# Sharing of the three turn banks between row-score matmuls and value accumulators: the `turns` schedule and the place of the row scores in the TensorE slot

A Trainium2 kernel in raw Bass, reviewed for correctness before it was run.

## The reference

~~~python
import numpy as np
import jax
import jax.numpy as jnp
def _softmax(x, axis=-1):
    return jax.nn.softmax(x, axis=axis)
def _gelu(x):
    return jax.nn.gelu(x, approximate=True)
def _silu(x):
    return jax.nn.silu(x)
def _sigmoid(x):
    return jax.nn.sigmoid(x)
def _layernorm(x, axis=-1, eps=1e-5):
    m = jnp.mean(x, axis=axis, keepdims=True)
    v = jnp.var(x, axis=axis, keepdims=True)
    return (x - m) / jnp.sqrt(v + eps)
def _scatter_add(tgt, idx, src, axis=0):
    return tgt.at[idx].add(src)
def _segment_sum(src, seg, n):
    return jax.ops.segment_sum(src, seg, n)
kernel_name = 'mk_conv_preact_d1_conv_nchw512_4d1f68'
def setup_inputs(seed: int = 0):
    np.random.seed(seed)
    _w = jnp.asarray
    def _rec_inputs():
        import jax
        import jax.numpy as jnp
        _gk = jax.random.key(seed)
        x = 7.22e-05 + 1 * jax.random.normal(jax.random.fold_in(_gk, 1), (16, 512, 32, 32), jnp.float32)
        return x
    x = _rec_inputs()
    def _L0_conv_setup():
        import jax, jax.numpy as jnp
        import numpy as np
        NUM_HEADS = 8
        HEAD_SIZE = 64
        N_EMBED = 512
        key = jax.random.key(seed)
        ks = jax.random.split(key, 6)
        B, C, H, W = (16, N_EMBED, 32, 32)
        x = jax.random.normal(ks[0], (B, C, H, W), dtype=jnp.float32)
        s = 1.0 / np.sqrt(N_EMBED)
        Wq = jax.random.normal(ks[1], (NUM_HEADS, N_EMBED, HEAD_SIZE), dtype=jnp.float32) * s
        Wk = jax.random.normal(ks[2], (NUM_HEADS, N_EMBED, HEAD_SIZE), dtype=jnp.float32) * s
        Wv = jax.random.normal(ks[3], (NUM_HEADS, N_EMBED, HEAD_SIZE), dtype=jnp.float32) * s
        Wproj = jax.random.normal(ks[4], (NUM_HEADS * HEAD_SIZE, N_EMBED), dtype=jnp.float32) * s
        bproj = jax.random.normal(ks[5], (N_EMBED,), dtype=jnp.float32) * 0.01
        return {'x': x, 'Wq': Wq, 'Wk': Wk, 'Wv': Wv, 'Wproj': Wproj, 'bproj': bproj}
    _L0_conv_all = _L0_conv_setup()
    _L0_conv_in = {k: v for k, v in _L0_conv_all.items() if k in ('Wq', 'Wk', 'Wv', 'Wproj', 'bproj', )}
    del _L0_conv_all
    return {
        "x": x,
        "L0_conv_Wq": _L0_conv_in["Wq"],
        "L0_conv_Wk": _L0_conv_in["Wk"],
        "L0_conv_Wv": _L0_conv_in["Wv"],
        "L0_conv_Wproj": _L0_conv_in["Wproj"],
        "L0_conv_bproj": _L0_conv_in["bproj"],
    }
def reference(x, L0_conv_Wq, L0_conv_Wk, L0_conv_Wv, L0_conv_Wproj, L0_conv_bproj):
    import jax
    import jax.numpy as jnp
    def _L0_conv_ref(x, Wq, Wk, Wv, Wproj, bproj):
        import jax, jax.numpy as jnp
        import numpy as np
        NUM_HEADS = 8
        HEAD_SIZE = 64
        N_EMBED = 512
        B, C, H, W = x.shape
        T = H * W
        xs = jnp.reshape(x, (B, T, C))
        q = jnp.einsum('btc,hcd->bhtd', xs, Wq)
        k = jnp.einsum('btc,hcd->bhtd', xs, Wk)
        v = jnp.einsum('btc,hcd->bhtd', xs, Wv)
        scale = 1.0 / jnp.sqrt(jnp.asarray(HEAD_SIZE, dtype=x.dtype))
        scores = jnp.einsum('bhtd,bhsd->bhts', q, k) * scale
        att = jax.nn.softmax(scores, axis=-1)
        out = jnp.einsum('bhts,bhsd->bhtd', att, v)
        out = jnp.transpose(out, (0, 2, 1, 3)).reshape(B, T, -1)
        out = out @ Wproj + bproj
        return jnp.reshape(out, (B, C, H, W))
    def _gn(v, G=32, eps=1e-5):
        B_, C_, H_, W_ = v.shape
        g = v.reshape(B_, G, C_ // G, H_, W_)
        m = jnp.mean(g, axis=(2, 3, 4), keepdims=True)
        s = jnp.var(g, axis=(2, 3, 4), keepdims=True)
        return ((g - m) / jnp.sqrt(s + eps)).reshape(v.shape)
    def _ln_c(v, eps=1e-6):
        m = jnp.mean(v, axis=1, keepdims=True)
        s = jnp.var(v, axis=1, keepdims=True)
        return (v - m) / jnp.sqrt(s + eps)
    def _ln_t(v, eps=1e-5):
        m = jnp.mean(v, axis=-1, keepdims=True)
        s = jnp.var(v, axis=-1, keepdims=True)
        return (v - m) / jnp.sqrt(s + eps)
    def _to_tokens(v):
        B_, C_, H_, W_ = v.shape
        return v.reshape(B_, C_, H_ * W_).transpose(0, 2, 1)
    def _from_tokens(t, like):
        B_, C_, H_, W_ = like.shape
        return t.transpose(0, 2, 1).reshape(B_, C_, H_, W_)
    x = x + _L0_conv_ref(_gn(x), L0_conv_Wq, L0_conv_Wk, L0_conv_Wv, L0_conv_Wproj, L0_conv_bproj)
    return x
_drawn_inputs = setup_inputs
def setup_inputs(seed=0):
    import zlib
    import numpy as np
    out = dict(_drawn_inputs(seed))
    spreads = {}
    factors = {'L0_conv_bproj': 5.544}
    for name, (base, spread) in spreads.items():
        noise = np.random.default_rng([zlib.crc32(name.encode()), seed]).standard_normal(out[name].shape)
        drawn = base * np.exp(spread * noise) if base else spread * noise
        out[name] = jnp.asarray(drawn.astype(out[name].dtype))
    for name, factor in factors.items():
        out[name] = (out[name] * factor).astype(out[name].dtype)
    return out
~~~

## The kernel before

This version deadlocked:

~~~text
DeadlockException: Deadlock detected!
simulate(): machine quiescent with 17 timeline(s) still parked — deadlock:
  core 0 I-3123: parked on DeviceAcquire { device: Engine { engine: PE, component: WAIT_STAGE }, role: OTHER, parts: DeviceParts { mask: 65535, mode: 0 } }
  core 0 I-3123: parked on SemWait { wait: SyncWait { sync_type: semaphore, id: 145, ant_name: Some("rows_used"), wait_mode: sem_ge_reg, wait_value: None, wait_reg: Some("PE_tmp_3120") }, receive_overhead_ns: 29 }
  core 0 I-3125: parked on DeviceAcquire { device: Engine { engine: PE, component: WAIT_STAGE }, role: OTHER, parts: DeviceParts { mask: 65535, mode: 0 } }
  core 0 I-413: parked on SemWait { wait: SyncWait { sync_type: semaphore, id: 141, ant_name: Some("taken0"), wait_mode: sem_ge_reg, wait_value: None, wait_reg: Some("SP_tmp_410") }, receive_overhead_ns: 0 }
  core 0 I-6265: parked on SemWait { wait: SyncWait { sync_type: semaphore, id: 150, ant_name: Some("pv_done"), wait_mode: sem_ge_reg, wait_value: None, wait_reg: Some("Activation_tmp_6212") }, receive_overhead_ns: 8 }
  core 0 I-6267: parked on DeviceAcquire { device: Engine { engine: Activation, component: WAIT_STAGE }, role: OTHER, parts: DeviceParts { mask: 65535, mode: 0 } }
  core 0 I-6268: parked on DeviceAcquire { device: Engine { engine: Activation, component: WAIT_STAGE }, role: OTHER, parts: DeviceParts { mask: 65535, mode: 0 } }
[cut]
~~~

Parts that the change does not touch are left out, as marked.

~~~python
from contextlib import ExitStack
import concourse.bass as bass
from concourse import mybir
F32 = mybir.dt.float32
F32R = mybir.dt.float32r
ALU = mybir.AluOpType
ACT = mybir.ActivationFunctionType
AX = mybir.AxisListType
P = 128
GROUPS = 32
EPS = 1e-5
ST, TURN, WB = 0, 3, 6
CHUNKS = {"qk": 4, "qn": 4, "v": 4, "xt": 4, "proj": 4, "mean": 1, "var": 1, "mt": 1}
RES = 3
BLOCKS = 16
AHEAD = 3
POOL_BLOCKS = (1, 4, 5, 6, 7, 8, 9, 11, 12, 13, 15)
VALUE_BANK = (0, 1, 2, 0, 1, 2, 0, 1, 2, 0, 1, 2, 0, 1, 2, 1)
WORK = {
    "plain": ((1, "mt", 1, 0, 1), (10, "mt", 0, 0, 1), (10, "qn", 0, 0, 3), (12, "qn", 1, 0, 3),
        (12, "qn", 0, 3, 4), (13, "qn", 1, 3, 4)),
    "values": ((1, "mt", 1, 0, 1), (3, "v", 0, 0, 4), (6, "v", 1, 0, 4), (10, "mt", 0, 0, 1),
        (11, "qn", 0, 0, 3), (11, "qn", 1, 0, 2), (12, "qn", 0, 3, 4), (13, "qn", 1, 2, 4)),
    "norm": ((1, "mt", 1, 0, 1), (6, "mean", 0, 0, 1), (9, "var", 0, 0, 1), (10, "mt", 0, 0, 1),
        (11, "qn", 0, 0, 2), (12, "qn", 0, 2, 4), (12, "qn", 1, 0, 2), (13, "qn", 1, 2, 4)),
    "tokens": ((0, "xt", 0, 0, 4), (1, "mt", 1, 0, 1), (2, "xt", 1, 0, 4), (3, "xt", 2, 0, 4),
        (5, "xt", 3, 0, 4), (9, "mean", 1, 0, 1), (10, "mt", 0, 0, 1), (11, "var", 1, 0, 1),
        (14, "xt", 4, 0, 4)),
    "next": ((0, "mt", 1, 0, 1), (1, "xt", 5, 0, 4), (2, "xt", 6, 0, 4), (3, "xt", 7, 0, 4),
        (4, "qk", 0, 0, 4), (5, "qk", 1, 0, 4), (6, "v", 0, 0, 4), (7, "v", 1, 0, 4), (9, "v", 2, 0, 4),
        (10, "v", 3, 0, 4), (11, "mt", 0, 0, 1), (12, "qn", 0, 0, 4), (13, "qn", 1, 0, 4)),
    "proj": ((1, "mt", 1, 0, 1), (3, "proj", 0, 0, 4), (4, "proj", 1, 0, 4), (5, "proj", 2, 0, 4),
        (6, "proj", 3, 0, 4), (8, "proj", 4, 0, 4), (9, "mt", 0, 0, 1), (10, "proj", 5, 0, 4),
        (11, "proj", 6, 0, 4), (12, "qn", 0, 0, 4), (13, "qn", 1, 0, 4), (14, "proj", 7, 0, 4)),
}
MAXIMA = {
    "plain": (0, 0, 2, 1, 1, 1, 2, 0, 1, 2, 1, 2, 1, 1, 1, 0),
    "values": (0, 0, 2, 1, 2, 0, 2, 0, 1, 1, 2, 2, 1, 0, 2, 0),
    "norm": (0, 2, 0, 1, 1, 1, 2, 1, 0, 1, 1, 2, 1, 1, 2, 0),
    "tokens": (0, 1, 1, 1, 1, 1, 1, 1, 1, 2, 1, 2, 1, 2, 0, 0),
    "next": (0, 0, 0, 0, 0, 0, 0, 2, 2, 2, 2, 2, 2, 2, 2, 0),
    "proj": (0, 1, 1, 1, 2, 0, 1, 2, 1, 2, 1, 1, 1, 1, 1, 0),
}
STAT_SLOTS = ((1, 2, 3, 3), (5, 6, 7, 8))
MEAN_SLOTS = (5, 8)
NORM_SLOTS = ((12, 12, 14, 15), (13, 13, 14, 15))
DEN_SLOTS = (9, 1)
INV_SLOTS = (10, 3)
ROWS_SLOTS = (12, 6)
OUT_SLOTS = (15, 7)
FIRST = {
    "plain": ((0, 8), (), (0, 7, 14)),
    "values": ((0, 8), (), ()),
    "norm": ((0, 8), (), ()),
    "tokens": ((0, 8), (15,), (8,)),
    "next": ((0, 8), (), (6, 13, 14)),
    "proj": ((0, 8), (), ()),
}
def step_kind(h, has_next, proj):
    if proj:
        return "proj"
    if h in (1, 2):
        return "values"
    if not has_next:
        return "plain"
    return {3: "norm", 6: "tokens", 7: "next"}.get(h, "plain")
def fillers(h, has_next, proj):
    slots = [[] for _ in range(BLOCKS)]
    for slot, kind, a, lo, hi in WORK[step_kind(h, has_next, proj)]:
        if kind == "v" and h in (1, 2):
            a += 4 + 2 * (h - 1)
        if not has_next and (h >= 6 and kind == "qn" or h == 7 and (kind, a) == ("mt", 0)):
            continue
        slots[slot].append((kind, a, lo, hi))
    return slots
def max_blocks(h, has_next, proj):
    if h == 7 and not has_next:
        return (0,) * BLOCKS
    return MAXIMA[step_kind(h, has_next, proj)]
def turns(h, per_slot, first):
    value = VALUE_BANK[2 * h]
    user = [None, None, None]
    row_turn, value_turn = [], []
    age = {b: -1 for b in range(3)}
    user[VALUE_BANK[2 * h - 1]] = ("value", -1)
    clock = 0
    for i in range(BLOCKS):
        tc, t = divmod(i, 8)
        for part in (("rows", "value") if i in first else ("value", "rows")):
            clock += 1
            if part == "value" and t == 0:
                value = VALUE_BANK[2 * h + tc]
                value_turn.append(user[value])
                user[value] = ("value", tc)
                age[value] = clock + 100
                if tc:
                    age[VALUE_BANK[2 * h]] = clock
            if part == "rows":
                for _ in range(per_slot[i]):
                    clock += 1
                    closed = {VALUE_BANK[2 * h + tc]}
                    if t == 0 and i in first:
                        closed.add(VALUE_BANK[2 * h + tc - 1])
                    bank = min((b for b in range(3) if b not in closed), key=lambda b: age[b])
                    row_turn.append((bank, user[bank]))
                    user[bank] = ("row", len(row_turn) - 1)
                    age[bank] = clock
    return row_turn, value_turn
PROJ_SLOTS = tuple(slot for slot, kind, *_ in WORK["proj"] if kind == "proj")
class Plan:
    def __init__(self, batches):
        self.prologue = [("mean", 0), ("var", 0)] + [("xt", t) for t in range(4)]
        self.prologue += [("mean", 1), ("var", 1)] + [("xt", t) for t in range(4, 8)]
        self.prologue += [("qk", 0), ("qk", 1), ("qn", 0), ("qn", 1), ("v", 0), ("v", 1), ("mt", 0), ("v", 2), ("v", 3)]
        self.place = {("start", 0, e): n for n, e in enumerate(self.prologue)}
        n = len(self.prologue)
        self.steps = {}
        for section, ks in (("first", [0]), ("body", range(1, 9)), ("last", range(1, 8))):
            if section == "last":
                n = body_start + self.per_batch * (batches - 1)
            if section == "body":
                body_start = n
            for k in ks:
                has_next = section != "last"
                slots = fillers(k % 8, has_next, k == 8)
                assert not slots[BLOCKS - 1]
                ends = []
                for s, slot in enumerate(slots):
                    for kind, a, lo, hi in slot:
                        if lo == 0:
                            assert len(ends) < 2 or ends[-2] < s
                            ends.append(BLOCKS)
                        if hi == CHUNKS[kind]:
                            ends[-1] = s
                self.steps[section, k] = slots
                for s in slots:
                    for kind, a, lo, hi in s:
                        if lo == 0:
                            self.place[section, k, (kind, a)] = n
                            n += 1
            if section == "body":
                self.per_batch = n - body_start
        for t in range(8):
            self.place["last", 8, ("proj", t)] = n + t
        assert self.per_batch % 2 == 0
class Step:
    def __init__(self, eng, it, section, k, plan, last_batch, bases):
        self.eng, self.it, self.section, self.k = eng, it, section, k
        self.plan, self.bases = plan, bases
        self.h = k % 8
        self.has_next = section != "last"
        self.slots = plan.steps.get((section, k))
        self.first = FIRST[step_kind(self.h, self.has_next, section == "body" and k == 8)]
        self.looped = section == "body"
        self.row_turn, self.value_turn = turns(
            self.h, max_blocks(self.h, self.has_next, self.looped and k == 8), self.first[0])
    def at(self, per_batch, const):
        if not self.looped:
            return per_batch * self.it + const
        if per_batch not in self.bases:
            self.bases[per_batch] = self.eng.snap(self.it * per_batch)
        return self.bases[per_batch] + const
    def heads(self, per_head, ahead=0, more=0):
        return self.at(8 * per_head, per_head * (self.k + ahead) + more)
    def batches(self, per_batch, more):
        return self.at(per_batch, more)
    def bank(self, kind, arg, back=0):
        n = self.plan.place[self.section, self.k - back, (kind, arg)]
        per = self.plan.per_batch
        if self.looped:
            return n % 2, self.at(per // 2, n // 2)
        return n % 2, n // 2
    def done(self, slot):
        pieces = self.slots[slot - 1] if slot else []
        return [(kind, a) for kind, a, lo, hi in pieces if hi == CHUNKS[kind]]
def attention_block(nc, x, Wq, Wk, Wv, Wproj, bproj, out):
    B, C, H_, W_ = x.shape
    T = H_ * W_
    NH, _, D = Wq.shape
    CH = C // P
    TT = T // P
    TC = T // 512
    SCALE = D ** -0.5
    PER_GROUP = T // GROUPS
    assert (C, T, NH, D, CH, TT, TC) == (512, 1024, 8, 64, 4, 8, 2)
    plan = Plan(B)
    xv = x.rearrange("b c h w -> b (c h w)").rearrange("b (k p c) -> b p k c", p=P, c=C)
    ov = out.rearrange("b c h w -> b (c h w)").rearrange("b (k p c) -> b p k c", p=P, c=C)
    inv_dram = nc.dram_tensor("inv_dram", (1, 512), F32).ap()
    with ExitStack() as ctx:
        def sb(name, shape, dt=F32):
            return ctx.enter_context(nc.sbuf_tensor(name, shape, dt))
        def sem(name):
            return ctx.enter_context(nc.semaphore(name))
        wqk_h = sb("wqk_h", [P, CH, NH, P], F32R)
        wqk_l = sb("wqk_l", [P, CH, NH, P], F32R)
        wv_h = sb("wv_h", [P, CH, C], F32R)
        wv_l = sb("wv_l", [P, CH, C], F32R)
        wp = sb("wp", [P, CH, C])
        bias = sb("bias", [P, C])
        ident = sb("ident", [P, P])
        group_avg = sb("group_avg", [P, P])
        xh = sb("xh", [P, CH, T], F32R)
        xl = sb("xl", [P, CH, T], F32R)
        VW = 2 * D + 1
        vh = sb("vh", [P, TT, NH // 2, VW], F32R)
        vl = sb("vl", [P, TT, NH // 2, VW], F32R)
        q_hh = sb("q_hh", [P, 2, T], F32R)
        q_lm = sb("q_lm", [P, 2, T], F32R)
        k_hl = sb("k_hl", [P, 2, T], F32R)
        k_h1 = sb("k_h1", [P, 2, T], F32R)
# ... lines 212 to 233 left out
        ps = [ctx.enter_context(nc.psum_tensor(f"bank{n}", [P, 512], F32)) for n in range(8)]
# ... lines 235 to 276 left out
        res_bias = sem("res_bias")
        per_pool = len(POOL_BLOCKS)
        per_dve = BLOCKS - per_pool
        def lo_wait(eng, s, i):
            ahead, i = divmod(i, BLOCKS)
            if i in POOL_BLOCKS:
                eng.wait_ge(prob_l_pool, s.heads(per_pool, ahead, POOL_BLOCKS.index(i) + 1))
            else:
                n = sum(j not in POOL_BLOCKS for j in range(i + 1))
                eng.wait_ge(prob_l_ready, s.heads(per_dve, ahead, n))
        def entry_taken(eng, s, kind, a, back=0):
# ... lines 288 to 292 left out
        def tile_count(s, t, credit=16):
            r = t % RES
            return s.batches(16 * len(range(r, TT, RES)), credit + 16 * (t // RES + 1))
        def rows(h):
            return (slice(0, D), D) if h % 2 == 0 else (slice(D, P), D - 1)
        def turn_free(eng, s, user):
            if user is None:
                eng.wait_ge(rows_used, s.heads(BLOCKS, 1))
            elif user[0] == "row":
                eng.wait_ge(rows_used, s.heads(BLOCKS, 1, user[1] + 1))
            elif not (s.section == "first" and user[1] < 0):
                eng.wait_ge(acc_ready, s.heads(2, 0, user[1] + 1))
        def run(eng, step):
            step(Step(eng, 0, "first", 0, plan, B, None))
            with eng.Fori(0, B - 1) as it:
                bases = {}
# ... lines 309 to 318 left out
        def _(sp):
# ... lines 320 to 353 left out
            def den_to_square(s, ahead, tc):
                sp.wait_ge(acc_ready, s.heads(2, ahead, tc + 1))
                r = rows(s.h + ahead)[1]
                sp.dma_start(den[:, :], acc[r:r + 1, tc, :]).then_inc(den_in, 16)
            def inv_to_rows(s, ahead, tc):
                sp.wait_ge(inv_ready, s.heads(2, ahead, tc + 1))
                sp.dma_start(inv_dram[0:1, :].rearrange("a (p f) -> (a p) f", p=32), inv[:, :]).then_inc(inv_out, 16)
                sp.wait_ge(inv_out, s.heads(32, ahead, 16 * (tc + 1)))
                sp.dma_start(inv_b[rows(s.h + ahead)[0], :],
                             inv_dram[0, :].partition_broadcast(D)).then_inc(inv_in, 16)
            def residual(s, t, b):
# ... lines 365 to 369 left out
            def step(s):
                first = s.section == "first"
                for i in range(BLOCKS):
                    if i == DEN_SLOTS[1] and not first:
                        den_to_square(s, -1, 1)
                    for kind, a in s.done(i):
# ... lines 376 to 380 left out
                        if kind == "qn":
                            twice(a, s.k % 2, s.heads(2, 2, a + 1))
                    if i == ROWS_SLOTS[1] and not first:
                        inv_to_rows(s, -1, 1)
                    if i == DEN_SLOTS[0]:
                        den_to_square(s, 0, 0)
                    if i == ROWS_SLOTS[0]:
                        inv_to_rows(s, 0, 0)
                    if s.h == 2 and i == 8 and s.has_next:
                        sp.wait_ge(xt_done, s.batches(8, 8))
                        for t in range(4):
# ... lines 392 to 417 left out
        def _(pe):
            def split_product(bank, cols, pairs, start, stop):
                n = len(pairs)
                for j, (w, m) in enumerate(pairs):
                    last = nc.tensor.matmul(ps[bank][:, cols], w, m, start=start and j == 0,
                                            stop=stop and j == n - 1)
                return last
            def entry(kind, a, lo, hi, bank, before, head, wait):
                w = ps[WB + bank]
                if lo == 0 and before is not None:
                    pe.wait_ge(taken[bank], before)
                wait()
# ... lines 430 to 473 left out
            def row_scores(slot, j, turn):
                t, half = divmod(j, 2)
                nc.tensor.matmul(ps[TURN + turn][:, :], q_hh[:, slot, t * P:(t + 1) * P],
                                 k_hl[:, slot, half * 512:(half + 1) * 512], start=True, stop=True).then_inc(rows_ready, 1)
            nothing = lambda: None
            n = 0
            def start_entry(kind, a, h=0, wait=nothing):
                pos = plan.place["start", 0, (kind, a)]
                before = pos // 2 if pos >= 2 else None
                entry(kind, a, 0, 4 if kind in ("qk", "qn", "v", "xt") else 1, pos % 2, before, h, wait)
            pe.wait_ge(consts, 9)
            for half in range(2):
                start_entry("mean", half, wait=lambda: pe.wait_ge(stat_done, 11 * half + 8))
                start_entry("var", half, wait=lambda: start_taken(pe, "mean", half))
                for t in range(4 * half, 4 * half + 4):
                    start_entry("xt", t, wait=lambda: pe.wait_ge(xn_ready, t + 1))
            pe.wait_ge(w_hi, 1)
            pe.wait_ge(w_lo, 1)
            for tc in range(2):
                for t in range(4 * tc + 2, 4 * tc + 4):
                    start_taken(pe, "xt", t)
                start_entry("qk", tc)
            for tc in range(2):
                start_entry("qn", tc, 1)
            pe.wait_ge(w_hi, 2)
            pe.wait_ge(w_lo, 2)
            start_entry("v", 0)
            start_entry("v", 1)
            for tc in range(2):
                start_taken(pe, "qk", tc)
                pe.wait_ge(qk_twice[0][tc], 32)
            for j in range(BLOCKS):
                if j >= 2:
                    pe.wait_ge(rows_used, j - 1)
                row_scores(0, j, j % 2)
                if j == 9:
                    start_entry("mt", 0, wait=lambda: pe.wait_ge(nmax_ready, 1))
            start_entry("v", 2)
            start_entry("v", 3)
            scores(0, 0, 0, lambda: pe.wait_ge(mrow_in[0], 16))
            scores(0, 1, 1, nothing)
            scores(0, 2, 2, nothing)
            pe.wait_ge(v_cols, 2)
            pe.wait_ge(wp_in, 16)
            def other_work(s, i):
                for kind, a, lo, hi in s.slots[i]:
                    bk, before = s.bank(kind, a)
                    def wait():
                        if kind == "xt":
                            pe.wait_ge(xn_ready, s.batches(8, 8 + a + 1))
                        if kind == "mean":
                            pe.wait_ge(stat_done, s.batches(22, 22 + 11 * a + 8))
                        if kind == "var":
                            entry_taken(pe, s, "mean", a)
                        if kind == "mt":
                            pe.wait_ge(nmax_ready, s.heads(2, 0 if a else 1, 2 if a else 1))
                        if kind == "proj" and a in (0, 4):
                            pe.wait_ge(o_ready, s.heads(2, 0, -1 if a == 0 else 0))
                    entry(kind, a, lo, hi, bk, before, (s.h + (2 if kind == "qn" else 1)) % NH, wait)
                per_slot = max_blocks(s.h, s.has_next, s.section == "body" and s.k == 8)
                for j in range(sum(per_slot[:i]), sum(per_slot[:i + 1])):
                    if j == 0:
                        pe.wait_ge(k_split, s.heads(2, 1, 2))
                        for a in range(2):
                            pe.wait_ge(qk_twice[(s.k + 1) % 2][a], s.at(16 * NH, 32 * ((s.k + 1) // 2 + 1)))
                    bank, user = s.row_turn[j]
                    turn_free(pe, s, user)
                    row_scores((s.k + 1) % 2, j, bank)
            def step(s):
                first = s.section == "first"
                end = s.h == 7 and not s.has_next
                for i in range(BLOCKS):
                    ahead, j = divmod(i + AHEAD, BLOCKS)
                    if not (end and ahead):
                        def wait():
                            pe.wait_ge(prob_h_ready, s.heads(BLOCKS, 0, i + 1 + early(s, i)))
                            if j == 0:
                                pe.wait_ge(mrow_in[0], s.heads(16, 1, 16))
                            if j == TT:
                                pe.wait_ge(mrow_in[1], s.heads(16, 0, 16))
                        scores((s.k + ahead) % 2, j, ring3(s, i + AHEAD), wait)
                    if i in s.first[0]:
                        other_work(s, i)
                    tc, t = divmod(i, TT)
                    pair = s.h // 2
                    if t == 0:
                        turn_free(pe, s, s.value_turn[tc])
                    if tc == 0 and t % 2 == 0 and s.h in (0, 4):
                        if first:
                            start_taken(pe, "v", t // 2)
                        elif s.h == 0:
                            entry_taken(pe, s, "v", t // 2, back=1)
                        else:
                            entry_taken(pe, s, "v", 4 + t // 2, back=3 - t // 4)
                    lo_wait(pe, s, i)
                    ring = ring3(s, i)
                    c0 = 0 if s.h % 2 == 0 else 1
                    v_hi_op, v_lo_op = vh[:, t, pair, c0:c0 + P], vl[:, t, pair, c0:c0 + P]
                    bank = TURN + VALUE_BANK[2 * s.h + tc]
                    nc.tensor.matmul(ps[bank][:, :], v_hi_op, prob_h[:, ring, :], start=t == 0, stop=False)
                    nc.tensor.matmul(ps[bank][:, :], v_lo_op, prob_h[:, ring, :], start=False, stop=False)
                    nc.tensor.matmul(ps[bank][:, :], v_hi_op, prob_l[:, ring, :],
                                     start=False, stop=t == TT - 1).then_inc(pv_done, 1)
                    if i not in s.first[0]:
                        other_work(s, i)
            run(pe, step)
            s = Step(pe, B - 1, "last", 8, plan, B, None)
            pe.wait_ge(o_ready, 2 * NH * B)
            for t in range(TT):
                bk, before = s.bank("proj", t)
                entry("proj", t, 0, 4, bk, before, 0, nothing)
        @block.scalar
        def _(act):
            raw_qk = o[:, :, :].rearrange("p a t -> p (a t)").rearrange("p (c h m) -> p c h m", c=CH, h=NH)
            def exp_to(out, bank):
                return nc.scalar.activation(out, ps[ST + bank][:, :], ACT.Exp, scale=SCALE)
            def take(kind, a, bank, slot, count):
                w = ps[WB + bank]
                if kind == "xt":
                    act.wait_ge(xt_done, count)
                    nc.scalar.copy(xh[:, :, a * P:(a + 1) * P],
                                   w[:, :].rearrange("p (c t) -> p c t", c=CH)).then_inc(xt_hi, 1)
                if kind in ("qk", "qn"):
                    cols = slice(a * 512, (a + 1) * 512)
                    act.wait_ge(qk_done, count)
                    nc.scalar.copy(q_hh[0:D, slot, cols], w[0:D, :])
                    nc.scalar.copy(k_h1[0:D, slot, cols], w[D:P, :]).then_inc(qk_hi, 1)
                if kind == "v":
                    half, e = divmod(a, 4)
                    act.wait_ge(v_done, count)
                    for j in range(2):
                        for odd in range(2):
                            last = nc.scalar.copy(
                                vh[:, 2 * e + j, 2 * half:2 * half + 2, odd * (D + 1):odd * (D + 1) + D],
                                w[:, j * 256:(j + 1) * 256].rearrange("p (a o d) -> p o a d", o=2, d=D)[:, odd])
                    last.then_inc(v_hi, 1)
            act.wait_ge(v_cols, 2)
            for kind, a in plan.prologue:
                if (kind, a) == ("xt", 4):
                    act.wait_ge(weights_in, 128)
                    nc.scalar.copy(wqk_h[:, :, :, :], raw_qk).then_inc(w_hi, 1)
                if (kind, a) == ("qk", 0):
                    act.wait_ge(wv_in, 64)
                    nc.scalar.copy(wv_h[:, :, :], wp[:, :, :]).then_inc(w_hi, 1)
                if kind in ("xt", "qk", "qn", "v"):
                    qn = kind == "qn"
                    take(kind, a, plan.place["start", 0, (kind, a)] % 2, int(qn), a + (3 if qn else 1))
            for n in range(AHEAD):
                act.wait_ge(scores_ready, n + 1)
                if n == 2:
                    act.wait_ge(prob_l_ready, 1)
                exp_to(prob[:, n % 2, :], n)
                exp_to(prob_h[:, n, :], n).then_inc(prob_h_ready, 1)
            def step(s):
                first = s.section == "first"
                end = s.h == 7 and not s.has_next
                for i in range(BLOCKS):
                    ahead, j = divmod(i + AHEAD, BLOCKS)
                    late = i in s.first[2]
                    if late:
                        for kind, a in s.done(i):
                            take_in_step(s, kind, a)
                    if not (end and ahead):
                        r3 = ring3(s, i + AHEAD)
                        act.wait_ge(scores_ready, s.heads(BLOCKS, ahead, j + 1))
                        lo_wait(act, s, i + 1)
                        exp_to(prob[:, j % 2, :], r3)
                    if i % TT == TT - 1:
                        copy_out(s, i // TT)
                    if not (end and ahead):
                        act.wait_ge(pv_done, s.heads(BLOCKS, 0, i + 1 + early(s, i)))
                        exp_to(prob_h[:, r3, :], r3).then_inc(prob_h_ready, 1)
                    if not late:
                        for kind, a in s.done(i):
                            take_in_step(s, kind, a)
            def copy_out(s, tc):
                act.wait_ge(pv_done, s.heads(BLOCKS, 0, 8 * (tc + 1)))
                if s.section != "first":
                    act.wait_ge(o_ready, s.heads(2, 0, tc - 1))
                nc.scalar.copy(acc[:, tc, :], ps[TURN + VALUE_BANK[2 * s.h + tc]][:, :]).then_inc(acc_ready, 1)
            def take_in_step(s, kind, a):
                bk, _ = s.bank(kind, a) if kind in ("xt", "qk", "qn", "v") else (0, 0)
                if kind == "qk":
                    take(kind, a, bk, (s.k + 1) % 2, s.heads(2, 1, a + 1))
                if kind == "qn":
                    take(kind, a, bk, s.k % 2, s.heads(2, 2, a + 1))
                if kind == "v":
                    take(kind, a, bk, 0, s.batches(8, (8 if s.h == 7 else 0) + a + 1))
                if kind == "xt":
                    take(kind, a, bk, 0, s.batches(8, 8 + a + 1))
            run(act, step)
        @block.vector
        def _(dve):
# ... lines 667 to 677 left out
            def take_mean(bank, count, at):
# ... lines 679 to 684 left out
                dve.wait_ge(stat_done, at(11))
                nc.vector.tensor_tensor(spread[:, :], dev2[:, :], mv[:, :, 1], ALU.add).then_inc(taken[bank], 1)
            def take_var(bank, count):
                dve.wait_ge(var_done, count)
                nc.vector.tensor_scalar(gvar[:, :], ps[WB + bank][:, 0:4], EPS, None, ALU.add).then_inc(taken[bank], 1)
            def norm(t, count):
                dve.wait_ge(rstd_ready, count)
# ... lines 692 to 726 left out
            def take_rows(half, bank, count):
                dve.wait_ge(mt_done, count)
                nc.vector.tensor_copy(mrow[:, half, :], ps[WB + bank][0:4, 0:P]).then_inc(taken[bank], 1)
            for tensor, value in ((vh, 1.0), (vl, 0.0)):
                nc.vector.memset(tensor[:, :, :, D:D + 1].bitcast(F32), value).then_inc(v_cols, 1)
            for t in range(4):
                token_stats(t, 16)
            dve.wait_ge(stat_done, 4)
            token_mean()
            for kind, a in plan.prologue:
# ... lines 737 to 747 left out
                if kind == "mean":
                    if a:
# ... lines 750 to 752 left out
                        token_mean()
                    take_mean(bk, a + 1, lambda n: 11 * a + n)
                elif kind == "var":
                    take_var(bk, a + 1)
                    for t in range(4):
                        norm(t, a + 1)
                elif kind == "mt":
# ... lines 760 to 762 left out
                    combine(1, BLOCKS)
                else:
                    qn = kind == "qn"
                    take(kind, a, bk, int(qn), a + 1, a + (3 if qn else 1))
                if (kind, a) == ("v", 1):
                    for j in range(10):
# ... lines 769 to 771 left out
            for n in range(AHEAD):
                if n in POOL_BLOCKS:
                    continue
                lo_part(n % 2, n, lambda: dve.wait_ge(prob_h_ready, n + 1))
            def step(s):
                first = s.section == "first"
                end = s.h == 7 and not s.has_next
                per_slot = max_blocks(s.h, s.has_next, s.section == "body" and s.k == 8)
                hj = 0
                for i in range(BLOCKS):
                    ahead, j = divmod(i + AHEAD, BLOCKS)
                    if s.h in (3, 6) and s.has_next:
                        half = int(s.h == 6)
                        for t in range(4):
                            if STAT_SLOTS[half][t] == i:
                                token_stats(t, s.batches(32, 48 + 16 * half))
                    token_means = s.has_next and (s.h, i) in ((3, MEAN_SLOTS[0]), (6, MEAN_SLOTS[1]))
                    if token_means:
                        dve.wait_ge(stat_done, s.batches(22, 22 + 11 * (s.h == 6) + 4))
                    for kind, a in s.done(i):
                        if kind == "mt":
                            take_rows(a, s.bank(kind, a)[0], s.heads(2, 0 if a else 1, 2 if a else 1))
                    def maxima():
                        nonlocal hj
                        for _ in range(per_slot[i - 1] if i else 0):
                            take_max(hj, s.heads(BLOCKS, 1, hj + 1), s.row_turn[hj][0])
                            hj += 1
                            if hj in (8, 16):
                                combine(hj // 8 - 1, s.heads(BLOCKS, 1, hj))
                    if i not in s.first[1]:
                        maxima()
                    if s.h == 7 and i == 14 and not end:
                        lo_part(0, ring3(s, 13 + AHEAD), lambda: dve.wait_ge(prob_h_ready, s.heads(BLOCKS, 1, 1)))
                    if j not in POOL_BLOCKS and not (end and ahead) and not (s.h == 7 and i == 13):
                        lo_part(j % 2, ring3(s, i + AHEAD),
                                lambda: dve.wait_ge(prob_h_ready, s.heads(BLOCKS, ahead, j + 1)))
                    if i in s.first[1]:
                        maxima()
                    if token_means:
                        token_mean()
                    for kind, a in s.done(i):
# ... lines 813 to 817 left out
                        elif kind == "v":
                            take(kind, a, bk, 0, s.batches(8, (8 if s.h == 7 else 0) + a + 1), None)
                        elif kind == "xt":
                            take(kind, a, bk, 0, s.batches(8, 8 + a + 1), None)
                        elif kind == "mean":
                            take_mean(bk, s.batches(2, 2 + a + 1), lambda n: s.batches(22, 22 + 11 * a + n))
                        elif kind == "var":
                            take_var(bk, s.batches(2, 2 + a + 1))
                        elif kind == "proj":
                            output(s, a, bk)
                    if i == INV_SLOTS[1] and not first:
                        reciprocal(s, -1, 1)
                    if i == INV_SLOTS[0]:
                        reciprocal(s, 0, 0)
                    if s.h in (3, 6) and s.has_next:
                        half = int(s.h == 6)
                        for t in range(4):
                            if NORM_SLOTS[half][t] == i:
                                norm(t, s.batches(2, 2 + half + 1))
            def reciprocal(s, ahead, tc):
                if not (s.section == "first" and tc == 0):
                    dve.wait_ge(o_ready, s.heads(2, ahead, tc))
                dve.wait_ge(den_in, s.heads(32, ahead, 16 * (tc + 1)))
                nc.vector.reciprocal(inv[:, :], den[:, :]).then_inc(inv_ready, 1)
            def output(s, t, bank):
                dve.wait_ge(proj_done, s.batches(8, t + 1))
                dve.wait_ge(res_bias, s.batches(8, t + 1))
                nc.vector.tensor_tensor(res[:, t % RES, :], ps[WB + bank][:, :], res[:, t % RES, :], ALU.add).then_inc(taken[bank], 1)
            run(dve, step)
            s = Step(dve, B - 1, "last", 8, plan, B, None)
# ... lines 848 to 851 left out
        def _(pool):
# ... lines 853 to 875 left out
            def normalise(s, ahead, tc):
                h = (s.h + ahead) % NH
                r = rows(h)[0]
                if s.section == "body" and s.k == 8:
                    pool.wait_ge(res_bias, s.batches(8, sum(p < OUT_SLOTS[tc] for p in PROJ_SLOTS)))
                end = s.h == 7 and not s.has_next
                blocks = 0 if s.slots is None else min(OUT_SLOTS[tc] + 1 + AHEAD, BLOCKS if end else 99)
                pool.wait_ge(prob_l_pool, s.heads(per_pool, 0, sum(j % BLOCKS in POOL_BLOCKS for j in range(blocks))))
                pool.wait_ge(inv_in, s.heads(32, ahead, 16 * (tc + 1)))
# ... lines 885 to 887 left out
            def add_bias(s, t):
                pool.wait_ge(res_in[t % RES], tile_count(s, t, 0))
                nc.gpsimd.tensor_tensor(res[:, t % RES, :], res[:, t % RES, :], bias[:, :], ALU.add).then_inc(res_bias, 1)
            def step(s):
                first = s.section == "first"
                end = s.h == 7 and not s.has_next
                for i in range(BLOCKS):
                    ahead, j = divmod(i + AHEAD, BLOCKS)
                    if j in POOL_BLOCKS and not (end and ahead):
                        lo_part(j % 2, ring3(s, i + AHEAD), s.heads(BLOCKS, ahead, j + 1))
                    if i == OUT_SLOTS[1] and not first:
                        normalise(s, -1, 1)
                    if i == OUT_SLOTS[0]:
                        normalise(s, 0, 0)
                    if any(kind == "var" for kind, a in s.done(i)):
                        entry_taken(pool, s, "var", 0 if s.h == 3 else 1)
                        rsqrt()
                    if s.section == "body" and s.k == 8:
# ... lines 906 to 914 left out
_INS = ["x", "L0_conv_Wq", "L0_conv_Wk", "L0_conv_Wv", "L0_conv_Wproj", "L0_conv_bproj"]
def kernel(**inputs):
# ... lines 917 to 921 left out
    for name in _INS:
        a = np.ascontiguousarray(inputs[name])
        arrays[f"in_{name}"] = a
        args.append(nc.dram_tensor(f"in_{name}", a.shape, mybir.dt.from_np(a.dtype), kind="ExternalInput").ap())
    shape = arrays["in_x"].shape
    args.append(nc.dram_tensor("out_x", shape, F32, kind="ExternalOutput").ap())
# ... lines 928 to 931 left out
~~~

## The change

The change reschedules the row-score matmuls, which produce the next head's score maxima, among three PSUM banks that also hold the value accumulators. Row scores move into their own helper, `other_rows`, and are issued after the slot's value matmuls in every slot, including those where other entries go first. `turns` becomes a per-slot rule: take the least recently used bank that does not hold the current accumulator. The last row score of slot 7 or 15 also stays off the bank that the next accumulator opens, so that TensorE does not stall there.

~~~diff
--- before.py
+++ after.py
@@ -76,36 +76,27 @@
 def max_blocks(h, has_next, proj):
     if h == 7 and not has_next:
         return (0,) * BLOCKS
     return MAXIMA[step_kind(h, has_next, proj)]
-def turns(h, per_slot, first):
-    value = VALUE_BANK[2 * h]
+def turns(h, per_slot):
     user = [None, None, None]
     row_turn, value_turn = [], []
     age = {b: -1 for b in range(3)}
     user[VALUE_BANK[2 * h - 1]] = ("value", -1)
-    clock = 0
     for i in range(BLOCKS):
         tc, t = divmod(i, 8)
-        for part in (("rows", "value") if i in first else ("value", "rows")):
-            clock += 1
-            if part == "value" and t == 0:
-                value = VALUE_BANK[2 * h + tc]
-                value_turn.append(user[value])
-                user[value] = ("value", tc)
-                age[value] = clock + 100
-                if tc:
-                    age[VALUE_BANK[2 * h]] = clock
-            if part == "rows":
-                for _ in range(per_slot[i]):
-                    clock += 1
-                    closed = {VALUE_BANK[2 * h + tc]}
-                    if t == 0 and i in first:
-                        closed.add(VALUE_BANK[2 * h + tc - 1])
-                    bank = min((b for b in range(3) if b not in closed), key=lambda b: age[b])
-                    row_turn.append((bank, user[bank]))
-                    user[bank] = ("row", len(row_turn) - 1)
-                    age[bank] = clock
+        value, after = VALUE_BANK[2 * h + tc], VALUE_BANK[(2 * h + tc + 1) % BLOCKS]
+        if t == 0:
+            value_turn.append(user[value])
+            user[value] = ("value", tc)
+            if tc:
+                age[VALUE_BANK[2 * h]] = 2 * i
+        for n in range(per_slot[i], 0, -1):
+            late = t == 7 and n == 1
+            bank = min((b for b in range(3) if b != value and not (late and b == after)), key=lambda b: age[b])
+            row_turn.append((bank, user[bank]))
+            user[bank] = ("row", len(row_turn) - 1)
+            age[bank] = 2 * i + 3 - n
     return row_turn, value_turn
 PROJ_SLOTS = tuple(slot for slot, kind, *_ in WORK["proj"] if kind == "proj")
 class Plan:
     def __init__(self, batches):
@@ -152,9 +143,9 @@
         self.slots = plan.steps.get((section, k))
         self.first = FIRST[step_kind(self.h, self.has_next, section == "body" and k == 8)]
         self.looped = section == "body"
         self.row_turn, self.value_turn = turns(
-            self.h, max_blocks(self.h, self.has_next, self.looped and k == 8), self.first[0])
+            self.h, max_blocks(self.h, self.has_next, self.looped and k == 8))
     def at(self, per_batch, const):
         if not self.looped:
             return per_batch * self.it + const
         if per_batch not in self.bases:
@@ -529,8 +520,9 @@
                             pe.wait_ge(nmax_ready, s.heads(2, 0 if a else 1, 2 if a else 1))
                         if kind == "proj" and a in (0, 4):
                             pe.wait_ge(o_ready, s.heads(2, 0, -1 if a == 0 else 0))
                     entry(kind, a, lo, hi, bk, before, (s.h + (2 if kind == "qn" else 1)) % NH, wait)
+            def other_rows(s, i):
                 per_slot = max_blocks(s.h, s.has_next, s.section == "body" and s.k == 8)
                 for j in range(sum(per_slot[:i]), sum(per_slot[:i + 1])):
                     if j == 0:
                         pe.wait_ge(k_split, s.heads(2, 1, 2))
@@ -575,8 +567,9 @@
                     nc.tensor.matmul(ps[bank][:, :], v_hi_op, prob_l[:, ring, :],
                                      start=False, stop=t == TT - 1).then_inc(pv_done, 1)
                     if i not in s.first[0]:
                         other_work(s, i)
+                    other_rows(s, i)
             run(pe, step)
             s = Step(pe, B - 1, "last", 8, plan, B, None)
             pe.wait_ge(o_ready, 2 * NH * B)
             for t in range(TT):
~~~

## The check

The check is the build for the chip, then a run in the instruction-level simulator with its race detector on. The run must end, and the outputs must be finite and agree with the reference within bounds. The ways it can end:

A. it passes
B. a data race: two accesses to the same memory (SBUF, PSUM or DRAM) that nothing orders, a PSUM bank conflict among them
C. a semaphore race: a wait that different increments can meet, or an increment or clear that is not ordered with a wait and can change what the wait sees
D. deadlock or hang: instructions wait on each other for ever, whether the build finds the cycle, the simulator stops, or the run times out
E. NaN or inf turns up in an output or on the way
F. wrong values: finite, but they differ from the reference by more than the check allows
G. a read of memory that was never written or still holds another tile's data, or an access out of bounds
H. the build refuses the kernel: no space, an operand or instruction that the hardware rules do not allow, or a check of the builder such as low-precision accumulation
I. the chip stops the program with an error

## The review, before the run

**Why the old order stuck.** The step kind "next" (h = 7) has two row scores in slot 8. The old code issued them before the value matmul and closed two of the three banks, so both took bank 0. The second waited for VectorE to use the first, which happens in VectorE slot 9. VectorE slot 8 comes earlier and can need `prob_h`, which ScalarE writes after `pv_done` from the blocked slot. ScalarE parked on `pv_done` and TensorE on `rows_used` fit this.

**General argument for the new order.** Rows issued in TensorE slot i are used at the start of VectorE slot i+1 (`per_slot[i - 1]`). Reaching that point needs VectorE slot i finished, hence ScalarE slot i, hence `pv_done` for slot i. `other_rows` now follows that matmul. A row in slot i may therefore wait for any row of slot i-1, and even for an earlier row of slot i.

**"next", h = 7.** Value banks are 2 then 1, and the previous accumulator is in 1.
- Slot 7: row 0 takes bank 0. Row 1 is `late`, so banks 2 and 1 are barred and it takes bank 0 again, behind row 0. VectorE slot 8 calls `maxima()` before any `lo_part`. Slot 7 there needs `prob_h` block 10 (`pv_done` 8, already issued) and entry v0 from slot 6. Row 0 is freed and row 1 proceeds.
- Slot 8: the value opens bank 1 behind `("value", -1)`. Row 2 takes bank 0 behind row 1. Row 3 takes bank 2 behind value 0, which `copy_out` released in ScalarE slot 7.
- Slots 9 to 14 alternate banks 0 and 2, always behind rows of the previous slot.

**"proj", k = 8.** Rows 6 and 7 in slot 7 take banks 1 and 2. The slot 8 value opens bank 1 behind row 6, which VectorE slot 8 uses first. Entry `("proj", 4)` precedes that value and waits for `o_ready` from Pool slot 7, which needs nothing from TensorE slot 8.

**Other kinds.** In plain, values, norm and tokens the slot 8 value waits for a row of slot 5 or 6. Each other reuse waits for an earlier slot's row or a copied accumulator. Every row list sums to 16. Slot 15 is always empty, so `late` acts only at slot 7.

**Bank safety.** The Trainium skill's PSUM page says different engines must be kept apart by bank and quadrant, and a starting matmul clears accumulation bits over its bank. `b != value` keeps rows off the open accumulator, including in slot 7 after its last matmul. Row reuse waits on `rows_used`, and accumulator reuse on `acc_ready`.

**Across steps.** The `user is None` case waits for all rows of the preceding step. The previous first-half accumulator bank is always retaken by a row in slot 8 or 9, so that wait covers it. The previous second-half bank carries `("value", -1)`. In the first section that wait is skipped, but the slot 0 value has already waited for `rows_used` 16. At the batch wrap, `VALUE_BANK[-1]` is 1, matching h = 7.

**Counts.** `rows_used` counts 16 per head and `acc_ready` 2 per head. Only VectorE and ScalarE respectively should raise them. `heads` continues correctly from k = 8 into the next trip's k = 1. TensorE and VectorE read the same `row_turn`. The `j == 0` waits moved intact.

**Batch boundary.** At h = 7 the `lo_part` of the next block 0 runs in VectorE slot 14 after `maxima()`. Slot 14 rows therefore do not wait on the larger `pv_done` count there. The next slot 0 value waits for VectorE slot 15 maxima, which need nothing from the next step.

**Build and numerics.** At most two of the three banks are barred, so `min` always has a candidate. No arithmetic, shape or dtype changes.

**Least trust.** The same-bank pair in slot 7 of "next" is the tightest wait. The `proj` step lies beyond where the old run appears to have stopped, so its residual buffers and output DMAs, partly not shown, are less proven.

Chances: A 75%, B 6%, C 2%, D 10%, E 1%, F 3%, G 1%, H 1%, I 1%.

Forecast: A

## The result

The version passed the check.

## Why

**The old order.** Row scores ran inside `other_work`, ahead of the value matmul in slots 0 and 8. By `MAXIMA`, only kind "next" has two rows in slot 8, where the old `turns` closed banks 1 and 2. Rows 2 and 3 both got bank 0, row 3 behind row 2.

In code order, TensorE issues row 2, waits for its use, issues row 3, and only then issues the value matmul that raises `pv_done`. ScalarE slot 8 waits for that `pv_done` before its `take_in_step` of entry `("v", 1)`. VectorE takes the same entry in slot 8, and uses row 2 only in slot 9.

If VectorE's take needs ScalarE's high part, the circle closes. That take is left out above, but ScalarE's copy ends in `.then_inc(v_hi, 1)`. The message fits: TensorE was parked on `rows_used` and ScalarE on `pv_done`, with register-held counts as in the loop.

**The new order.** `other_rows(s, i)` follows the `pv_done` matmul of its own slot. A row may now wait for a row of the previous slot, or for the row just before it, because the engines that must free it no longer need a value matmul queued behind the waiter.

**Kind "next", h = 7, with the new table:**
- Slot 7: row 0 takes bank 0. Row 1 is `late`, banks 2 and 1 are barred, and it takes bank 0 behind row 0. VectorE slot 8 runs `maxima()` before its `("v", 1)` take, and VectorE slot 7 needs no `pv_done` beyond 8, already issued, if `early` is 0 there.
- Slot 8: the value opens bank 1 behind `("value", -1)`. Row 2 takes bank 0 behind row 1. Row 3 takes bank 2 behind value 0, which `copy_out` releases in ScalarE slot 7.

Putting two rows back before the value, with two banks closed, is the earlier try.

**Kind "proj", slot 8.** The value opens bank 1 behind row 6 of slot 7. VectorE uses row 6 at the start of slot 8, before anything that needs this value.

**Open accumulators.** `b != value` keeps every row off the current accumulator, also after its last matmul in slot 7; from slot 8 on the wait in `turn_free` guards it until the copy. Without it a row given that bank before the accumulator's last matmul would wait on `acc_ready` for a copy that needs matmuls queued behind the row. With no such wait, its `start=True` would clear the accumulation bits of that bank and overwrite the partial sum. Reuse of a finished accumulator waits on `acc_ready` in `turn_free`.

**Step boundaries.** A bank with user `None` waits only for the previous step's rows. That is enough because a row retakes the previous first-half accumulator bank in slot 8 or 9. The line `age[VALUE_BANK[2 * h]] = 2 * i` sets that bank's age; the filter makes it a candidate once it is no longer `value`. A bank left with `("value", 0)` would lose its `acc_ready` wait.

**Matching tables.** TensorE takes the bank from `s.row_turn[j]` and VectorE from `s.row_turn[hj][0]`. One table serves both.

**Not settled.** The message does not name the step that stuck. The bodies of `early`, `ring3`, `take_max` and VectorE's `take` are left out. The `late` rule appears to be for speed: by the same count, allowing bank 1 in slot 7 of "next" would still leave a row that VectorE slot 8 frees. That variant was not run.

## On a chip

Nothing shown ran on a chip, so a clean simulator run leaves timing and collisions there untested. The Trainium skill's PSUM page says that two engines in one bank and quadrant at once raise an error and can give wrong data, so the `rows_used` and `acc_ready` waits must hold under the chip's timing too.

## The review in hindsight

The forecast was right, and the deciding step was working out "next" slots 7 and 8 bank by bank, then asking whether any wait needs work queued behind it on TensorE.

One step was loose. The review explains the old deadlock by "VectorE slot 8 comes earlier and can need `prob_h`". At i = 8 the block is j = 11, which is in `POOL_BLOCKS`, so VectorE has no `lo_part` there. The visible link is entry `("v", 1)` from slot 7: ScalarE takes it after its `pv_done` wait in slot 8, and VectorE takes it in slot 8 too. Slot 8 is not in the late list `(6, 13, 14)` of `FIRST["next"]`. Checking the block number would have shown this.

The general argument also leans on `early`, whose body is not printed; the review handled its one suspected use, at the batch boundary, with care. Neither point changes the conclusion.

## What to carry to other kernels

When a scheduled matmul waits for a bank, check that everything needed to free that bank is issued before the waiter on the same engine, the increments that other engines wait for included. Count the banks still open at each slot for every step kind: two users forced onto one bank inside one slot turn a stall into a deadlock if the consumer's earlier work depends on something behind the second user. When a table drives the choice, make every engine read the same table, and check what it forgets at a step boundary.
